# A change to a kernel

A Trainium2 kernel in Tile. Each change is traced through the code before it is run; then its result is given, and at the end why.

## The inputs

The reference program's inputs, by name, type and shape:

~~~text
x: float32 [8, 2048, 256]
adj: int32 [2048, 2048]
L0_gnn_Wq: float32 [256, 256]
L0_gnn_bq: float32 [256]
L0_gnn_Wk: float32 [256, 256]
L0_gnn_bk: float32 [256]
L0_gnn_Wv: float32 [256, 256]
L0_gnn_bv: float32 [256]
L0_gnn_Wo: float32 [256, 256]
L0_gnn_bo: float32 [256]
L0_gnn_gamma: float32 [256]
L0_gnn_beta: float32 [256]
L1_gnn_W: float32 [256, 256]
L1_gnn_a: float32 [128]
~~~

## The kernel

This version passes the check below.

~~~python
from contextlib import ExitStack
import concourse.bass as bass
import concourse.tile as tile
from concourse import mybir
from concourse.masks import make_identity
from concourse._compat import with_exitstack
F32 = mybir.dt.float32
BF16 = mybir.dt.bfloat16
I32 = mybir.dt.int32
FP8 = mybir.dt.float8e5
AF = mybir.ActivationFunctionType
ALU = mybir.AluOpType
PSUM = bass.MemoryType.PSUM
P = 128
EPS = 1e-5
GONE = -float(2**53)
NEG_MAX = -3.0e38
EDGE = 80.0
FULL = 57344.0
def bcast(ap, axis, n):
    ap = ap.unsqueeze(axis)
    shape = list(ap.shape)
    shape[axis] = n
    return ap.broadcast_to(shape)
def mean_rstd(nc, small, mv, n, tag):
    rstd = small.tile([P, n], F32, tag=tag, name=tag)
    nc.vector.tensor_scalar(rstd, mv[:, :, 1], EPS, None, ALU.add)
    nc.scalar.activation(rstd, rstd, AF.Sqrt)
    nc.vector.reciprocal(rstd, rstd)
    return rstd
def row_stats(nc, small, mv, row):
    st = small.tile([P, 6], F32, tag="st", name="st")
    nc.vector.bn_stats(st, row)
    nc.vector.bn_aggr(mv, st)
@with_exitstack
def layers(
    ctx, tc, x, adj, Wq, bq, Wk, bk, Wv, bv, Wo, bo, gamma, beta, W, a, x1, out, ident, dram, verdict
):
    nc = tc.nc
    B, N, F = x.shape
    H = 4
    DH = F // H
    QB = 512
    HALF = 2 * QB
    NQB = N // QB
    NKT = N // P
    NCH = N // 256
    NT = QB // P
    FC = F // P
    const = ctx.enter_context(tc.tile_pool(name="const_l", bufs=1))
    big = ctx.enter_context(tc.tile_pool(name="big", bufs=2))
    small = ctx.enter_context(tc.tile_pool(name="small", bufs=2))
    psum = ctx.enter_context(tc.tile_pool(name="psum", bufs=1, space=PSUM))
    ctx.enter_context(tc.manual_schedule())
    rest, used = [], [0]
    def pair(dtype=F32):
        n = QB if dtype == F32 else 2 * QB
        return psum.tile([P, 2, n], dtype, tag="big", name="big", bufs=3)
    def aux(dtype=F32):
        used[0] += 1
        return rest[0][:, 1, :] if rest else pair(dtype)[:, 0, :]
    def heads_tile(name, tag, bufs=2):
        return big.tile([P, 2, QB], F32, tag=tag, name=name, bufs=bufs)
    def load(rows, blk):
        xb = big.tile([P, NT, F], F32, tag="x", name="x", bufs=3)
        nc.sync.dma_start(xb, rows[blk * QB : (blk + 1) * QB, :].rearrange("(t p) f -> p t f", p=P))
        return xb
    def ahead(rows):
        coming = load(rows, 0)
        for blk in range(NQB):
            xb = coming
            if blk + 1 < NQB:
                coming = load(rows, blk + 1)
            yield xb
    power = const.tile([P, 1], F32, tag="power", name="power")
    nc.vector.memset(power, -0.5)
    def norms():
        rstd = small.tile([P, NKT], F32, tag="rstd", name="rstd", bufs=3)
        off = small.tile([P, NKT], F32, tag="off", name="off", bufs=3)
        return rstd, off
    def roots(mv, rstd, off, of):
        nc.gpsimd.tensor_scalar(rstd[:, of], mv[:, of, 1], EPS, None, ALU.add)
        nc.gpsimd.tensor_tensor(rstd[:, of], rstd[:, of], power.broadcast_to([P, of.stop - of.start]), ALU.pow)
        nc.gpsimd.tensor_scalar(off[:, of], mv[:, of, 0], -1.0, None, ALU.mult)
        nc.gpsimd.tensor_tensor(off[:, of], off[:, of], rstd[:, of], ALU.mult)
    def normal(xb, blk, two, norm):
        rstd, off = norm
        hs = []
        for t in (2 * two, 2 * two + 1):
            n = blk * NT + t
            h = big.tile([P, F], F32, tag="h", name="h", bufs=3)
            nc.scalar.activation(
                h, xb[:, t, :], AF.Relu, scale=rstd[:, n : n + 1], bias=off[:, n : n + 1]
            )
            hs.append(h)
        return hs
    def narrow(to, lhsT, rhs, start, stop):
        for j in range(0, P, 32):
            nc.tensor.matmul(to[j : j + 32], lhsT[:, j : j + 32], rhs, start=start, stop=stop)
    def flip(to, tile):
        nc.tensor.transpose(to, tile, ident)
    def turn(hs, two, hT):
        ps = aux().rearrange("p (t c r) -> p c t r", t=2, c=FC)
        for u in range(2):
            for c in range(FC):
                flip(ps[:, c, u, :], hs[u][:, c * P : (c + 1) * P])
        nc.scalar.copy(
            hT[:, :, two * 256 : (two + 1) * 256].rearrange("p c (t r) -> p c t r", t=2), ps
        )
    def block_turned(xb, blk, norm, hT):
        hs = normal(xb, blk, 0, norm)
        yield True
        turn(hs, 0, hT)
        hs = normal(xb, blk, 1, norm)
        yield
        turn(hs, 1, hT)
        yield
    def sides(rhs, two, hT):
        ps = aux().rearrange("p (t f) -> p t f", t=2)
        for u in range(2):
            t = 2 * two + u
            for ic in range(FC):
                narrow(
                    ps[:, u, :],
                    hT[:, ic, t * P : (t + 1) * P],
                    rhs[:, ic, :],
                    start=(ic == 0),
                    stop=(ic == FC - 1),
                )
        return ps
    aside = []
    quiet = []
    here = [-3]
    def tick():
        moved = False
        for steps_of in list(quiet):
            got = next(steps_of, quiet)
            if got is quiet:
                quiet.remove(steps_of)
            moved = moved or got is not False
        return moved
    def advance():
        moved = tick()
        for steps_of in list(aside):
            got = next(steps_of, aside)
            if got is aside:
                aside.remove(steps_of)
            moved = moved or got is not False
            if got is None:
                if here[0] < 0:
                    aside.append(aside.pop(aside.index(steps_of)))
                break
        return moved
    def drain(until=lambda: False):
        while not until() and advance():
            pass
    limit = const.tile([P, NQB, NKT, QB], FP8, tag="limit", name="limit")
    below = const.tile([P, NQB, 2 * NT], I32, tag="below", name="below")
    made = []
    identb = const.tile([P, P], BF16, tag="identb", name="identb")
    nc.vector.tensor_copy(identb, ident)
    ones = const.tile([P, 32], F32, tag="ones", name="ones")
    nc.vector.memset(ones, 1.0)
    adj_in = [big.tile([P, 1024], I32, tag="kv", name="adj_in", bufs=12) for _ in range(3)]
    masks = big.tile([P, 2, 1024], BF16, tag="kv", name="masks", bufs=12)
    def make_limit(qb):
        parts = [(t, half) for t in range(NT) for half in range(2)]
        def fetch(k):
            t, half = parts[k]
            q0 = qb * QB + t * P
            raw = adj_in[(qb * len(parts) + k) % 3]
            nc.sync.dma_start(raw, adj[q0 : q0 + P, half * 1024 : (half + 1) * 1024])
            return raw
        def cast(k):
            m = masks[:, k % 2, :]
            nc.scalar.copy(m, raws[k])
            nc.vector.tensor_reduce(
                below[:, qb, k : k + 1], raws[k], mybir.AxisListType.X, ALU.min
            )
            return m
        raws = [fetch(k) for k in range(3)]
        yield True
        m = cast(0)
        yield True
        for k, (t, half) in enumerate(parts):
            if k + 3 < len(parts):
                raws.append(fetch(k + 3))
            ps = aux(BF16).rearrange("p (k q) -> p k q", q=P)
            for j in range(8):
                nc.tensor.transpose(ps[:, j, :], m[:, j * P : (j + 1) * P], identb)
            nc.vector.tensor_scalar(
                limit[:, qb, half * 8 : (half + 1) * 8, t * P : (t + 1) * P],
                ps, 0.0, 0.5, ALU.not_equal, ALU.subtract, saturate=False,
            )
            if k + 1 < len(parts):
                m = cast(k + 1)
            else:
                made.append(qb)
            yield
    def other_limits():
        for qb in range(1, NQB):
            yield from make_limit(qb)
    qkv, norm_of = {}, {}
    TURN = (1, NCH - 2, 2 * NCH - 2, 3 * NCH + 1)
    def first_of(b):
        return (b - 1) * NQB * NCH
    def block(b, blk, xb, turned, qs, ks, vs):
        def due(*slots):
            return b == 0 or here[0] >= first_of(b) + slots[blk]
        while not due(*TURN):
            yield False
        hT = big.tile([P, FC, QB], F32, tag="hT", name="hT", bufs=1)
        yield from block_turned(xb, blk, norm_of[b], hT)
        turned.append(blk)
        while b == 1 and len(made) < NQB:
            yield False
        for name in ("qkv" if blk == 2 else "kvq"):
            while not due(*{
                "k": (0, 0, 3 * NCH - 1, 3 * NCH + 1),
                "v": (0, 0, 3 * NCH + 1, 3 * NCH + 3),
                "q": (NCH - 2, 2 * NCH - 2, 3 * NCH - 2, 4 * NCH - 2),
            }[name]):
                yield False
            if name == "v":
                r = big.tile([P, NT, F], F32, tag="kv", name="v", bufs=12)
                for two in range(NT // 2):
                    nc.scalar.copy(r[:, 2 * two : 2 * two + 2, :], sides(wT["v"], two, hT))
                    if two == 1:
                        vs.append(r)
                    yield
                continue
            if name == "q":
                r = big.tile([P, FC, QB], F32, tag="q", name="qT", bufs=4)
            else:
                r = big.tile([P, FC, QB], F32, tag="kv", name="kT", bufs=12)
            for oc in range(FC):
                ps = aux()
                for ic in range(FC):
                    narrow(
                        ps,
                        wT[name][:, ic, oc * P : (oc + 1) * P],
                        hT[:, ic, :],
                        start=(ic == 0),
                        stop=(ic == FC - 1),
                    )
                nc.scalar.activation(
                    r[:, oc, :], ps, AF.Identity, bias=bcol[name][:, oc : oc + 1], scale=PART[name]
                )
                if oc == FC - 1:
                    (qs if name == "q" else ks).append(r)
                yield
    def batch(b):
        qkv[b] = ([], [], [])
        rstd, off = norm_of[b] = norms()
        mv = small.tile([P, NKT, 2], F32, tag="mv", name="mv", bufs=1)
        ready, turned = [], []
        def slot():
            n = here[0]
            while b and here[0] < n + 1:
                yield False
        def statistics():
            for blk in range(NQB):
                while (
                    here[0] < first_of(b) + TURN[blk] - 2 or len(turned) < blk
                    if b
                    else blk > len(turned) + 1
                ):
                    yield False
                xb = load(x[b], blk)
                yield True
                yield from slot()
                for t in range(NT):
                    row_stats(nc, small, mv[:, blk * NT + t, :], xb[:, t, :])
                    if b and t % 2:
                        yield True
                roots(mv, rstd, off, slice(blk * NT, (blk + 1) * NT))
                yield from slot()
                ready.append(xb)
        quiet.append(statistics())
        for blk in range(NQB):
            while len(ready) <= blk:
                yield False
            yield from block(b, blk, ready[blk], turned, *qkv[b])
    first_batch, first_limit = batch(0), make_limit(0)
    next(first_batch)
    for _ in range(2):
        next(quiet[0])
    PART = {"q": 0.5 / EDGE, "k": 1.0}
    wT = {}
    for name, w in (("q", Wq), ("k", Wk), ("v", Wv), ("o", Wo)):
        raw = big.tile([P, FC, F], F32, tag="c", name="w_raw")
        nc.sync.dma_start(raw, w.rearrange("(c p) f -> p c f", p=P))
        if name == "k":
            next(first_limit)
        if name == "o":
            got = big.tile([P, FC, F], F32, tag="c", name="w_halves")
            for oc in range(FC):
                nc.vector.tensor_copy(
                    got[:, oc, :].rearrange("p (s h d) -> p h s d", s=2, h=H),
                    raw[:, oc, :].rearrange("p (h s d) -> p h s d", s=2, h=H),
                )
            raw = got
        wT[name] = const.tile([P, FC, F], F32, tag=f"w{name}", name=f"w{name}")
        for ic in range(FC):
            ps = aux()[:, :F]
            for oc in range(FC):
                nc.tensor.transpose(
                    ps[:, oc * P : (oc + 1) * P], raw[:, oc, ic * P : (ic + 1) * P], ident
                )
            nc.scalar.copy(wT[name][:, ic, :], ps)
    bcol = {}
    for name, v in (("q", bq), ("k", bk)):
        bcol[name] = const.tile([P, FC], F32, tag=f"b{name}", name=f"b{name}")
        nc.sync.dma_start(bcol[name], v.rearrange("(c p) -> p c", p=P))
    nc.scalar.mul(bcol["q"], bcol["q"], PART["q"])
    brow = {}
    for name, v in (("o", bo), ("gamma", gamma), ("beta", beta)):
        brow[name] = const.tile([P, F], F32, tag=f"r{name}", name=f"r{name}")
        nc.sync.dma_start(brow[name], v.partition_broadcast(P))
    bv_col = small.tile([P, 2], F32, tag="bv", name="bv", bufs=1)
    for s in range(2):
        for h in range(H):
            f0 = h * DH + 32 * s
            nc.sync.dma_start(bv_col[32 * h : 32 * h + 32, s : s + 1], bv[f0 : f0 + 32].unsqueeze(1))
    spread_bv = big.tile([P, 2, P], F32, tag="h", name="spread_bv", bufs=3)
    nc.vector.tensor_copy(spread_bv, bcast(bv_col, 2, P))
    def bias():
        ps = aux()[:, :F]
        for s in range(2):
            nc.tensor.matmul(
                ps, spread_bv[:, s, :], wT["o"][:, s, :], start=(s == 0), stop=(s == 1)
            )
        nc.vector.scalar_tensor_tensor(brow["o"], ps, float(NCH), brow["o"], ALU.mult, ALU.add)
        yield
    def scores(qb, kt, hp, qs, ks):
        ps = pair()
        for hh in range(2):
            own = slice(hh * DH, (hh + 1) * DH)
            nc.tensor.matmul(
                ps[:, hh, :],
                ks[kt // NT][own, hp, (kt % NT) * P : (kt % NT + 1) * P],
                qs[qb][own, hp, :],
                start=True,
                stop=True,
            )
        e = heads_tile("E", "E", 10)
        nc.vector.scalar_tensor_tensor(
            e, ps, -0.5, bcast(limit[:, qb, kt, :], 1, 2), ALU.max, ALU.min
        )
        return e
    def exponential(e):
        nc.scalar.activation(e, e, AF.Exp, scale=0.25 * EDGE)
    def weigh(kt, part, es, vs, both, first):
        for h in range(H):
            mine = slice(h * DH + 32 * part, h * DH + 32 * part + 32)
            nc.tensor.matmul(
                both[32 * h : 32 * h + 32, part, :],
                vs[kt // NT][:, kt % NT, mine],
                es[h // 2][:, h % 2, :],
                start=first,
                stop=not first,
            )
    def add_up(es, sums):
        for h in range(H):
            nc.tensor.matmul(
                sums[32 * h : 32 * h + 32, :], ones, es[h // 2][:, h % 2, :], start=True, stop=True
            )
    def divide(sums):
        s = big.tile([P, QB], F32, tag="s", name="s", bufs=1)
        nc.scalar.copy(s, sums)
        got = small.tile([P, 16], F32, tag="sum", name="sum")
        nc.sync.dma_start(got, s[0:P:32, :].rearrange("h (j i) -> h j i", i=16))
        return got
    def spread(got):
        nc.vector.reciprocal(got, got)
        held = dram.tile([H, QB], F32, tag="inv", name="inv", bufs=3)
        nc.sync.dma_start(held.rearrange("h (j i) -> (h j) i", i=16), got)
        r = big.tile([P, QB], F32, tag="r", name="r", bufs=1)
        for h in range(H):
            nc.sync.dma_start(r[32 * h : 32 * h + 32, :], held[h, :].partition_broadcast(32))
        return r
    def accumulate(acc, both, r, first):
        to = acc if first else heads_tile("c", "c")
        for part in range(2):
            nc.vector.tensor_tensor(to[:, part, :], both[:, part, :], r, ALU.mult)
        if not first:
            nc.gpsimd.tensor_tensor(acc, acc, to, ALU.add)
    def finish(b, qb, acc):
        rstd, off = norm_of[b]
        xb = load(x[b], qb)
        n = here[0]
        while here[0] < n + 1:
            yield False
        yield True
        o = big.tile([P, NT, F], F32, tag="o", name="o")
        for t in range(NT):
            i = qb * NT + t
            nc.scalar.activation(
                o[:, t, :], xb[:, t, :], AF.Relu, scale=rstd[:, i : i + 1], bias=off[:, i : i + 1]
            )
        nc.gpsimd.tensor_tensor(o, o, bcast(brow["o"], 1, NT), ALU.add)
        yield True
        while here[0] < n + 2:
            yield False
        mv = small.tile([P, NT, 2], F32, tag="mv2", name="mv2")
        for two in range(NT // 2):
            ps = aux().rearrange("p (t f) -> p t f", t=2)
            for u in range(2):
                t = 2 * two + u
                for part in range(2):
                    narrow(
                        ps[:, u, :],
                        acc[:, part, t * P : (t + 1) * P],
                        wT["o"][:, part, :],
                        start=(part == 0),
                        stop=(part == 1),
                    )
            mine = o[:, 2 * two : 2 * two + 2, :]
            nc.vector.tensor_tensor(mine, mine, ps, ALU.add)
        yield
        for t in range(NT):
            row_stats(nc, small, mv[:, t, :], o[:, t, :])
        rstd2 = small.tile([P, NT], F32, tag="rstd2", name="rstd2")
        off2 = small.tile([P, NT], F32, tag="off2", name="off2")
        roots(mv, rstd2, off2, slice(0, NT))
        yield True
        n = here[0]
        while here[0] < n + 1:
            yield False
        for t in range(NT):
            nc.scalar.activation(
                o[:, t, :], o[:, t, :], AF.Identity,
                scale=rstd2[:, t : t + 1], bias=off2[:, t : t + 1],
            )
            if t == 1:
                yield True
        for k in range(3):
            if k == 1:
                xb = load(x[b], qb)
            yield True
            n = here[0]
            while here[0] < n + 1:
                yield False
            more = (bcast(brow["gamma"], 1, NT), bcast(brow["beta"], 1, NT), xb)[k]
            nc.gpsimd.tensor_tensor(o, o, more, ALU.add if k else ALU.mult)
        nc.gpsimd.dma_start(
            x1[b][qb * QB : (qb + 1) * QB, :].rearrange("(t p) f -> p t f", p=P), o
        )
        yield True
        n = here[0]
        while here[0] < n + 1:
            yield False
        for t in range(NT):
            row_stats(nc, small, moments[:, b, qb * NT + t, :], o[:, t, :])
        yield True
    shared = {}
    moments = const.tile([P, B, NKT, 2], F32, tag="moments", name="moments")
    least = const.tile([P, B, H], F32, tag="least", name="least")
    spans = const.tile([P, B, 2 * H], F32, tag="spans", name="spans")
    def sources_of(W, a):
        w = const.tile([P, FC, F], F32, tag="wq", name="w")
        nc.sync.dma_start(w, W.rearrange("(c p) f -> p c f", p=P))
        a_sb = big.tile([P, 4, DH], F32, tag="h", name="a", bufs=3)[:, :2, :]
        nc.sync.dma_start(a_sb, a.rearrange("(s d) -> s d", s=2).partition_broadcast(P))
        yield True
        wa = const.tile([P, FC, 32], F32, tag="wa", name="wa")
        nc.gpsimd.memset(wa, 0.0)
        for ic in range(FC):
            for s in range(2):
                prod = big.tile([P, H, DH], F32, tag="h", name="prod", bufs=3)
                nc.gpsimd.tensor_tensor(
                    prod, w[:, ic, :].rearrange("p (h d) -> p h d", h=H), bcast(a_sb[:, s, :], 1, H), ALU.mult
                )
                yield True
                nc.vector.tensor_reduce(
                    wa[:, ic, H * s : H * s + H], prod, mybir.AxisListType.X, ALU.add
                )
        shared["w"], shared["wa"] = w, wa
    def preparation(b):
        w, wa = shared["w"], shared["wa"]
        rstd, off = norms()
        roots(moments[:, b], rstd, off, slice(0, NKT))
        norm = rstd, off
        yield True
        er = const.tile([P, NQB, P], F32, tag="wv", name="er")
        hTs = []
        for blk, xb in enumerate(ahead(x1[b])):
            if blk == 0:
                yield True
            hT = big.tile([P, FC, QB], F32, tag="kv", name="hT1", bufs=12)
            yield from block_turned(xb, blk, norm, hT)
            ps = aux()[:, :P]
            for ic in range(FC):
                for c in range(NT):
                    nc.tensor.matmul(
                        ps[32 * c : 32 * c + 32, :],
                        wa[:, ic, :],
                        hT[:, ic, c * P : (c + 1) * P],
                        start=(ic == 0),
                        stop=(ic == FC - 1),
                    )
            nc.scalar.copy(er[:, blk, :], ps)
            hTs.append(hT)
            yield
        ends = small.tile([P, 2], F32, tag="ends", name="ends")
        nc.vector.tensor_reduce(ends[:, 0:1], er, mybir.AxisListType.XY, ALU.max)
        nc.vector.tensor_reduce(ends[:, 1:2], er, mybir.AxisListType.XY, ALU.min)
        held = dram.tile([2 * H, NQB, NT, P], F32, tag=f"er{b}", name=f"er{b}")
        for c in range(NT):
            nc.sync.dma_start(held[:, :, c, :], er[32 * c : 32 * c + 2 * H, :, :])
        bounds = dram.tile([P, 2], F32, tag=f"ends{b}", name=f"ends{b}")
        nc.sync.dma_start(bounds, ends)
        gm = big.tile([P, P, 2], F32, tag="h", name="gm", bufs=3)
        nc.sync.dma_start(
            gm.rearrange("p k s -> p (k s)"), bounds.rearrange("k s -> (k s)").partition_broadcast(P)
        )
        for _ in range(3):
            yield True
        top = small.tile([P, 2 * H], F32, tag="top", name="top")
        low = small.tile([P, 2 * H], F32, tag="bottom", name="bottom")
        each = gm.rearrange("p (c k) s -> p s k c", k=32)
        nc.vector.tensor_reduce(top, each[:, 0, : 2 * H, :], mybir.AxisListType.X, ALU.max)
        nc.vector.tensor_reduce(low, each[:, 1, : 2 * H, :], mybir.AxisListType.X, ALU.min)
        off_s = small.tile([P, H], F32, tag="off_s", name="off_s")
        nc.scalar.activation(off_s, top[:, :H], AF.Copy, scale=-0.8)
        off_d = small.tile([P, H], F32, tag="off_d", name="off_d")
        nc.scalar.activation(off_d, top[:, H:], AF.Copy, scale=-1.0)
        nc.gpsimd.tensor_tensor(spans[:, b, :], top, low, ALU.subtract)
        nc.gpsimd.tensor_tensor(least[:, b, :], top[:, :H], low[:, H:], ALU.add)
        yield True
        ps = aux().rearrange("p (b k) -> p b k", k=P)
        for blk in range(NQB):
            flip(ps[:, blk, :], er[:, blk, :])
        ed = ps.rearrange("p b (c k) -> p (b c) k", k=32)[:, :, H : 2 * H]
        far = small.tile([P, NKT, H], F32, tag="far", name="far")
        nc.vector.scalar_tensor_tensor(far, ed, -0.8, bcast(off_s, 1, NKT), ALU.mult, ALU.add)
        logs = small.tile([P, NKT // 2, 2, H], F32, tag="logs", name="logs", bufs=1)
        nc.vector.tensor_tensor(
            logs.rearrange("p n s h -> p (n s) h"), ed, bcast(off_d, 1, NKT), ALU.add
        )
        yield
        quot = small.tile([P, NKT // 2, H], F32, tag="quot", name="quot")
        nc.gpsimd.tensor_tensor(quot, logs[:, :, 0, :], logs[:, :, 1, :], ALU.subtract)
        nc.scalar.activation(far, far, AF.Exp)
        share = small.tile([P, NKT // 2, 2, H], F32, tag="share", name="share")
        nc.scalar.activation(share, logs, AF.Exp)
        yield True
        nc.scalar.activation(quot, quot, AF.Exp)
        for_sums = big.tile([P, NKT // 2, H, 32], F32, tag="o", name="for_sums")
        nc.scalar.copy(for_sums, bcast(share[:, :, 1, :], 3, 32))
        yield True
        while b == 0 and here[0] < (B - 1) * NQB * NCH + 3 * NCH + 4:
            yield False
        qn = []
        flat = share.rearrange("p n s h -> p (n s) h")
        for blk in range(NQB):
            q = big.tile([P, NT, F], F32, tag="kv", name="qn", bufs=12)
            for two in range(2):
                ps = sides(w, two, hTs[blk])
                n = blk * NT + 2 * two
                nc.vector.tensor_tensor(
                    q[:, 2 * two : 2 * two + 2, :].rearrange("p t (h d) -> p (t h) d", h=H),
                    ps.rearrange("p t (h d) -> p (t h) d", h=H),
                    bcast(flat[:, n : n + 2, :].rearrange("p t h -> p (t h)"), 2, DH),
                    ALU.mult,
                )
                if two == 1:
                    qn.append(q)
                if blk == NQB - 1 and two == 1:
                    shared[b] = qn, held, off_s, far, quot, for_sums
                yield
    def fill(qb):
        while here[0] < (B - 1) * NQB * NCH + qb * NCH + NCH - 1:
            yield False
        for two in range(NKT // 2):
            mine = limit[:, qb, 2 * two : 2 * two + 2, :]
            nc.scalar.activation(mine, mine, AF.Relu, scale=2.0 * FULL, saturate=False)
            yield True
    def last_batch():
        yield from batch(B - 1)
        yield from sources_of(W, a)
        yield from preparation(0)
    steps = [(b, qb, c) for b in range(B) for qb in range(NQB) for c in range(NCH)]
    aside += [first_batch, first_limit]
    for _ in range(6):
        advance()
    aside.append(bias())
    accs = {}
    def prepared(step):
        b, qb, c = step
        drain(lambda: qb in made and b in qkv and len(qkv[b][1]) > c // 2 and len(qkv[b][0]) > qb)
        qs, ks, _ = qkv[b]
        tiles = [[scores(qb, 2 * c + k, hp, qs, ks) for hp in range(2)] for k in range(2)]
        for e in tiles[0]:
            exponential(e)
        yield tiles
        for e in tiles[1]:
            exponential(e)
        added = []
        for hp in range(2):
            both = heads_tile("add", "add")
            nc.gpsimd.tensor_tensor(both, tiles[0][hp], tiles[1][hp], ALU.add)
            added.append(both)
        yield added
    weights = {}
    for n in range(-2, len(steps)):
        here[0] = n
        if n >= 0:
            b, qb, c = steps[n]
            if n == 0:
                aside.append(other_limits())
            b1 = 1 if n == 1 else b + 2 if (qb, c) == (NQB - 1, NCH - 2) else B
            if b1 < B:
                aside.append(batch(b1) if b1 + 1 < B else last_batch())
            if b == B - 1 and c == NCH - 2:
                aside.append(fill(qb))
            drain(lambda: len(qkv[b][2]) > c // 2)
            both = psum.tile([P, 2, QB], F32, tag="both", name="both")
            def contexts(k):
                for part in range(2):
                    weigh(2 * c + k, part, weights[n][0][k], qkv[b][2], both, k == 0)
            contexts(0)
        used[0] = 0
        advance()
        coming = prepared(steps[n + 2]) if n + 2 < len(steps) else iter(())
        weights[n + 2] = [next(coming, None)]
        inside = -1 <= n < len(steps) - 1
        if inside:
            sums = pair()[:, 0, :]
            add_up(weights[n + 1][1], sums)
            got = divide(sums)
        weights[n + 2].append(next(coming, None))
        if n >= 0:
            contexts(1)
            if c == 0:
                accs[qb] = heads_tile("acc", "acc")
            accumulate(accs[qb], both, r, c == 0)
            weights.pop(n)
            if c == NCH - 1:
                quiet.append(finish(b, qb, accs[qb]))
        if inside:
            r = spread(got)
        if n < NQB * NCH or used[0] == 0 or qb == NQB - 1 or qb == 0 and c < NCH // 2:
            advance()
        else:
            tick()
    inverse_most = const.tile([P, 4 * B], F32, tag="most", name="most")
    def sources(held, hp, half):
        es = []
        for hh in range(2):
            e = big.tile([P, HALF], F32, tag="add", name="es")
            nc.sync.dma_start(
                e,
                held[2 * hp + hh, 2 * half : 2 * half + 2, :, :]
                .rearrange("b c p -> (b c p)")
                .partition_broadcast(P),
            )
            es.append(e)
        return es
    def nears(es, hp, off_s):
        got = []
        for hh in range(2):
            h = 2 * hp + hh
            near = places[hh]
            nc.scalar.activation(
                near.rearrange("p b q -> p (b q)"), es[hh], AF.Exp, scale=0.8, bias=off_s[:, h : h + 1]
            )
            got.append(near)
        return got
    def clipped(jt, hp, half, near, far):
        got = []
        for hh in range(2):
            h = 2 * hp + hh
            e = heads_tile("e", "E", 10)
            nc.vector.scalar_tensor_tensor(
                e, near[hh], far[:, jt, h : h + 1], limit[:, 2 * half : 2 * half + 2, jt, :],
                ALU.max, ALU.min,
            )
            got.append(e)
        return got
    def weigh_rows(jt, hp, es, qn, acc):
        for blk in range(2):
            for q in range(4):
                nc.tensor.matmul(
                    acc[32 * q : 32 * q + 32, blk, :],
                    qn[jt // NT][:, jt % NT, hp * P + 32 * q : hp * P + 32 * q + 32],
                    es[q // 2][:, blk, :],
                    start=(jt == 0),
                    stop=(jt == NKT - 1),
                )
    def add_up_rows(m, hp, parts, for_sums, den):
        for k, ts in enumerate(parts):
            for q in range(4):
                nc.tensor.matmul(
                    den[32 * q : 32 * q + 32, :],
                    for_sums[:, m, 2 * hp + q // 2, :],
                    ts[q // 2][:, q % 2, :],
                    start=(m == 0 and k == 0),
                    stop=(m == NKT // 2 - 1 and k + 1 == len(parts)),
                )
    def mine(to, blk, hp):
        return to[blk * QB : (blk + 1) * QB, hp * P : (hp + 1) * P].rearrange("(t p) f -> p t f", p=P)
    def ending(k, cT, dT):
        b, hp, half = passes[k]
        xs = big.tile([P, 2, NT, P], F32, tag="acc", name="xh")
        for blk in range(2):
            nc.sync.dma_start(xs[:, blk, :, :], mine(x1[b], 2 * half + blk, hp))
        yield True
        ps = aux().rearrange("p (c k) -> p c k", c=NT)
        for c in range(NT):
            flip(ps[:, c, :], dT[:, c * P : (c + 1) * P])
        r = small.tile([P, 2, NT, 2], F32, tag="inverse", name="inverse")
        nc.vector.reciprocal(r, ps.rearrange("p c (h b k) -> p b c h k", h=2, b=2)[:, :, :, :, 0])
        nc.vector.tensor_reduce(
            inverse_most[:, k : k + 1], r.rearrange("p b c h -> p (b c h)"), mybir.AxisListType.X, ALU.max
        )
        yield
        for blk in range(2):
            ps = aux().rearrange("p (t f) -> p t f", t=NT)
            for t in range(NT):
                flip(ps[:, t, :], cT[:, blk, t * P : (t + 1) * P])
            both = big.tile([P, 2, NT, P], F32, tag="c", name="z")
            z, low = both[:, 0, :, :], both[:, 1, :, :]
            nc.vector.tensor_tensor(
                z.rearrange("p t (h d) -> p (t h) d", h=2),
                ps.rearrange("p t (h d) -> p (t h) d", h=2),
                bcast(r[:, blk, :, :].rearrange("p c h -> p (c h)"), 2, DH),
                ALU.mult,
            )
            yield
            xh = xs[:, blk, :, :]
            nc.scalar.activation(low, z, AF.Relu, scale=-1.0)
            nc.scalar.activation(low, low, AF.Exp, scale=-1.0)
            nc.scalar.activation(z, z, AF.Relu)
            nc.scalar.activation(xh, xh, AF.Copy, bias=-1.0)
            yield True
            nc.gpsimd.tensor_tensor(z, z, low, ALU.add)
            nc.gpsimd.tensor_tensor(xh, xh, z, ALU.add)
            yield True
            nc.sync.dma_start(mine(out[b], 2 * half + blk, hp), xh)
    LAG = 2
    places = [pair() for _ in range(3)]
    rest.append(places[2])
    passes = [(b, hp, half) for b in range(B) for hp in range(2) for half in range(2)]
    rounds = [(k, jt) for k in range(len(passes)) for jt in range(NKT)]
    drain(lambda: 0 in shared)
    following, near = {0: sources(shared[0][1], 0, 0)}, []
    def begun(k, jt):
        b, hp, half = passes[k]
        if jt == 0:
            near[:] = nears(following.pop(k), hp, shared[b][2])
        return clipped(jt, hp, half, near, shared[b][3])
    ready = [begun(*rounds[0]), begun(*rounds[1])]
    due, ts, acc, den = [], None, None, None
    for s, (k, jt) in enumerate(rounds):
        here[0] = len(steps) + s // 4
        b, hp, half = passes[k]
        qn, held, off_s, far, quot, for_sums = shared[b]
        if s + 2 < len(rounds):
            ready.append(begun(*rounds[s + 2]))
        now = ready.pop(0)
        if jt == 0:
            acc = psum.tile([P, 2, QB], F32, tag="both", name="acc1")
            if hp == half == 0 and b + 1 < B:
                aside.append(preparation(b + 1))
        if jt == (2 if k % 4 < 3 else 8) and k + 1 < len(passes):
            b1, hp1, half1 = passes[k + 1]
            drain(lambda: b1 in shared)
            following[k + 1] = sources(shared[b1][1], hp1, half1)
        weigh_rows(jt, hp, now, qn, acc)
        if jt % 2 == 0:
            ts = []
            for hh in range(2):
                t = heads_tile("t", "q", 4)
                h = 2 * hp + hh
                nc.scalar.activation(t, now[hh], AF.Copy, scale=quot[:, jt // 2, h : h + 1])
                ts.append(t)
        elif jt + 1 < NKT:
            for hh in range(2):
                nc.gpsimd.tensor_tensor(ts[hh], ts[hh], now[hh], ALU.add)
            due.append((s + LAG, jt // 2, [ts]))
        else:
            cT = big.tile([P, 2, QB], F32, tag="hT", name="cT", bufs=1)
            for blk in range(2):
                nc.scalar.copy(cT[:, blk, :], acc[:, blk, :])
            due.append((s, jt // 2, [ts, now]))
        while due and due[0][0] <= s:
            _, m, parts = due.pop(0)
            if m == 0:
                den = rest[0][:, 0, :]
            add_up_rows(m, hp, parts, for_sums, den)
        if jt == NKT - 1:
            dT = const.tile([P, QB], F32, tag="wk", name="dT")
            nc.scalar.copy(dT, den)
            aside.insert(0, ending(k, cT, dT))
        if jt != NKT - 3:
            advance()
    drain()
    bad = small.tile([P, 4], F32, tag="bad", name="bad", bufs=1)
    worst = small.tile([P, 4], F32, tag="worst", name="worst", bufs=1)
    nc.vector.tensor_reduce(worst[:, 0:1], spans, mybir.AxisListType.XY, ALU.max)
    nc.vector.tensor_reduce(worst[:, 1:2], least, mybir.AxisListType.XY, ALU.min)
    nc.vector.tensor_reduce(worst[:, 2:3], inverse_most, mybir.AxisListType.X, ALU.max)
    lowest = small.tile([P, 1], I32, tag="lowest", name="lowest", bufs=1)
    nc.vector.tensor_reduce(lowest, below, mybir.AxisListType.XY, ALU.min)
    nc.vector.tensor_copy(worst[:, 3:4], lowest)
    for k, (bound, op) in enumerate(
        ((60.0, ALU.is_gt), (-12.0, ALU.is_lt), (1e26, ALU.is_gt), (0.0, ALU.is_lt))
    ):
        nc.vector.tensor_scalar(bad[:, k : k + 1], worst[:, k : k + 1], bound, None, op)
    ps = aux()
    nc.tensor.matmul(ps[:1, :4], ones[:, 0:1], bad, start=True, stop=True)
    total = small.tile([1, 1], F32, tag="total", name="total", bufs=1)
    nc.vector.tensor_reduce(total, ps[:1, :4], mybir.AxisListType.X, ALU.add)
    nc.vector.tensor_scalar(verdict, total, 0.0, None, ALU.is_gt)
@with_exitstack
def gat_layer(ctx, tc, x1, adj, W, a, out, ident):
    nc = tc.nc
    B, N, F = out.shape
    H = 4
    D = F // H
    BLK = 512
    NB = N // BLK
    NT = BLK // P
    NI = N // P
    FC = F // P
    const = ctx.enter_context(tc.tile_pool(name="a_const", bufs=1))
    rows = ctx.enter_context(tc.tile_pool(name="a_rows", bufs=5))
    wide = ctx.enter_context(tc.tile_pool(name="a_wide", bufs=3))
    work = ctx.enter_context(tc.tile_pool(name="a_work", bufs=2))
    small = ctx.enter_context(tc.tile_pool(name="a_small", bufs=4))
    ps_big = ctx.enter_context(tc.tile_pool(name="a_ps_big", bufs=2, space=PSUM))
    ps_pj = ctx.enter_context(tc.tile_pool(name="a_ps_pj", bufs=1, space=PSUM))
    ps_o = ctx.enter_context(tc.tile_pool(name="a_ps_o", bufs=2, space=PSUM))
    def load_x(b, blk):
        xb = rows.tile([P, NT, F], F32, tag="x", name="x")
        nc.sync.dma_start(
            xb, x1[b][blk * BLK : (blk + 1) * BLK, :].rearrange("(t p) f -> p t f", p=P)
        )
        return xb
    first = [load_x(0, blk) for blk in range(NB)]
    w_sb = const.tile([P, FC, F], F32, tag="w", name="w")
    nc.sync.dma_start(w_sb, W.rearrange("(c p) f -> p c f", p=P))
    a_src = const.tile([P, 2], F32, tag="a_src", name="a_src")
    nc.vector.memset(a_src, 0.0)
    a_col = const.tile([P, 1], F32, tag="a_col", name="a_col")
    for hh in range(2):
        own = slice(hh * D, (hh + 1) * D)
        nc.sync.dma_start(a_src[own, hh : hh + 1], a[:D].unsqueeze(1))
        nc.sync.dma_start(a_col[own, :], a[D:].unsqueeze(1))
    a_dst = const.tile([P, P], F32, tag="a_dst", name="a_dst")
    nc.vector.tensor_copy(a_dst, a_col.broadcast_to([P, P]))
    mask = []
    for i in range(NI):
        raw = wide.tile([P, N], I32, tag="wide", name="adj_in")
        nc.sync.dma_start(raw, adj[i * P : (i + 1) * P, :])
        m = const.tile([P, N], BF16, tag=f"mask{i}", name=f"mask{i}")
        nc.vector.tensor_scalar(m, raw, 0.0, GONE, ALU.is_le, ALU.mult)
        mask.append(m)
    def pj():
        return ps_pj.tile([P, 1024], F32, tag="pj", name="pj")
    def project(xb):
        mv = small.tile([P, NT, 2], F32, tag="mv", name="mv", bufs=2)
        for t in range(NT):
            row_stats(nc, small, mv[:, t, :], xb[:, t, :])
        rstd = mean_rstd(nc, small, mv, NT, "rstd")
        ps = pj().rearrange("p (c f) -> p c f", c=2)
        for t in range(NT):
            h = work.tile([P, F], F32, tag="h", name="h")
            nc.vector.tensor_scalar(h, xb[:, t, :], mv[:, t, 0:1], 0.0, ALU.subtract, ALU.max)
            nc.scalar.activation(h, h, AF.Copy, scale=rstd[:, t : t + 1])
            for c in range(FC):
                nc.tensor.transpose(
                    ps[:, c, t * P : (t + 1) * P], h[:, c * P : (c + 1) * P], ident
                )
        hT = work.tile([P, FC, BLK], F32, tag="hT", name="hT", bufs=1)
        nc.scalar.copy(hT, ps)
        ps = pj().rearrange("p (t f) -> p t f", t=NT)
        for t in range(NT):
            for ic in range(FC):
                nc.tensor.matmul(
                    ps[:, t, :],
                    hT[:, ic, t * P : (t + 1) * P],
                    w_sb[:, ic, :],
                    start=(ic == 0),
                    stop=(ic == FC - 1),
                )
        qn = rows.tile([P, NT, F], F32, tag="qn", name="qn", bufs=7)
        nc.vector.tensor_copy(qn, ps)
        ps = pj().rearrange("p (c f) -> p c f", c=2)
        for oc in range(FC):
            for ic in range(FC):
                nc.tensor.matmul(
                    ps[:, oc, :],
                    w_sb[:, ic, oc * P : (oc + 1) * P],
                    hT[:, ic, :],
                    start=(ic == 0),
                    stop=(ic == FC - 1),
                )
        qT = rows.tile([P, FC, BLK], F32, tag="qT", name="qT", bufs=4)
        nc.scalar.copy(qT, ps)
        ps = pj()[:, : NT * H].rearrange("p (t h) -> p t h", h=H)
        for t in range(NT):
            for oc in range(FC):
                nc.tensor.matmul(
                    ps[:, t, 2 * oc : 2 * oc + 2],
                    qT[:, oc, t * P : (t + 1) * P],
                    a_src,
                    start=True,
                    stop=True,
                )
        es = small.tile([P, NT, H], F32, tag="es", name="es", bufs=8)
        nc.vector.tensor_scalar(es, ps, 0.8, None, ALU.mult)
        return xb, qn, qT, es
    def destinations(h, blocks):
        own = slice((h % 2) * D, (h % 2 + 1) * D)
        ed = work.tile([P, N], F32, tag="ed", name="ed")
        ed02 = work.tile([P, N], F32, tag="ed02", name="ed02")
        for two in range(NB // 2):
            ps = pj()
            for k in range(2):
                nc.tensor.matmul(
                    ps[:, k * BLK : (k + 1) * BLK],
                    a_dst[own, :],
                    blocks[2 * two + k][2][own, h // 2, :],
                    start=True,
                    stop=True,
                )
            cols = slice(two * 1024, (two + 1) * 1024)
            nc.vector.tensor_copy(ed[:, cols], ps)
            nc.scalar.activation(ed02[:, cols], ps, AF.Copy, scale=0.2)
        return ed, ed02
    def attend(h, i, ed, ed02, blocks):
        es = blocks[i // NT][3]
        e = wide.tile([P, N], F32, tag="wide", name="e")
        nc.vector.scalar_tensor_tensor(
            e, ed, es[:, i % NT, h : h + 1], ed02, ALU.add, ALU.max
        )
        top = small.tile([P, 1], F32, tag="top", name="top")
        nc.vector.tensor_tensor_reduce(
            e, e, mask[i], 1.0, NEG_MAX, ALU.add, ALU.max, top
        )
        nc.vector.tensor_scalar(top, top, -1.0, None, ALU.mult)
        return e, top
    def exponentials(e, top):
        den = small.tile([P, 1], F32, tag="den", name="den")
        nc.scalar.activation(e, e, AF.Exp, bias=top, accum_out=den)
        return den
    def turn(e):
        eT = []
        for half in range(2):
            ps = ps_big.tile([P, 8, P], F32, tag="eT", name="eT_ps")
            for k in range(8):
                j = half * 8 + k
                nc.tensor.transpose(ps[:, k, :], e[:, j * P : (j + 1) * P], ident)
            t = wide.tile([P, 8, P], F32, tag="eT", name="eT")
            nc.scalar.copy(t, ps)
            eT.append(t)
        return eT
    def weigh(h, eT, blocks):
        ps = ps_o.tile([P, D], F32, tag="o", name="o_ps")
        for j in range(NI):
            nc.tensor.matmul(
                ps,
                eT[j // 8][:, j % 8, :],
                blocks[j // NT][1][:, j % NT, h * D : (h + 1) * D],
                start=(j == 0),
                stop=(j == NI - 1),
            )
        return ps
    def finish(b, h, i, ps, den, blocks):
        r = small.tile([P, 1], F32, tag="r", name="r")
        nc.vector.reciprocal(r, den)
        lo = small.tile([P, D], F32, tag="lo", name="lo", bufs=2)
        hi = small.tile([P, D], F32, tag="hi", name="hi", bufs=2)
        nc.vector.tensor_scalar(lo, ps, r, 0.0, ALU.mult, ALU.min)
        nc.vector.tensor_scalar(hi, ps, r, 0.0, ALU.mult, ALU.max)
        nc.scalar.activation(lo, lo, AF.Exp)
        nc.gpsimd.tensor_scalar(lo, lo, -1.0, None, ALU.add)
        nc.gpsimd.tensor_tensor(hi, hi, lo, ALU.add)
        xb = blocks[i // NT][0]
        mine = xb[:, i % NT, h * D : (h + 1) * D]
        nc.gpsimd.tensor_tensor(mine, mine, hi, ALU.add)
        if h == H - 1 and i % NT == NT - 1:
            blk = i // NT
            nc.gpsimd.dma_start(
                out[b, blk * BLK : (blk + 1) * BLK, :].rearrange("(t p) f -> p t f", p=P), xb
            )
    blocks = [project(xb) for xb in first]
    steps = [(h, i) for h in range(H) for i in range(NI)]
    last = len(steps) - 1
    for b in range(B):
        eds = {0: destinations(0, blocks)}
        e, top = attend(*steps[0], *eds[0], blocks)
        den = exponentials(e, top)
        weighed = None
        following = []
        for n, (h, i) in enumerate(steps):
            if n < last:
                h1, i1 = steps[n + 1]
                e1, top1 = attend(h1, i1, *eds[h1], blocks)
            eT = turn(e)
            if n < last:
                den1 = exponentials(e1, top1)
            if n:
                finish(b, *steps[n - 1], *weighed, blocks)
            weighed = weigh(h, eT, blocks), den
            if i == NI // 2 and h + 1 < H:
                eds[h + 1] = destinations(h + 1, blocks)
            if h == H - 1 and i in (5, 9, 13) and b + 1 < B:
                following.append(project(load_x(b + 1, len(following))))
            e, den = e1, den1
        finish(b, *steps[last], *weighed, blocks)
        if b + 1 < B:
            following.append(project(load_x(b + 1, len(following))))
        blocks = following
@with_exitstack
def adj_preln_kernel(
    ctx: ExitStack,
    tc: tile.TileContext,
    x, adj, Wq, bq, Wk, bk, Wv, bv, Wo, bo, gamma, beta, W, a, out,
):
    nc = tc.nc
    B, N, F = x.shape
    const = ctx.enter_context(tc.tile_pool(name="const", bufs=1))
    dram = ctx.enter_context(tc.tile_pool(name="dram", bufs=1, space=bass.MemoryType.DRAM))
    ident = const.tile([P, P], F32, tag="ident", name="ident")
    make_identity(nc, ident)
    x1 = [dram.tile([N, F], F32, tag=f"x1_{b}", name=f"x1_{b}") for b in range(B)]
    verdict = const.tile([1, 1], I32, tag="verdict", name="verdict")
    layers(
        tc, x, adj, Wq, bq, Wk, bk, Wv, bv, Wo, bo, gamma, beta, W, a, x1, out, ident, dram, verdict
    )
    with tc.If(nc.values_load(verdict, min_val=0, max_val=1) != 0):
        gat_layer(tc, x1, adj, W, a, out, ident)
_INS = [
    "x", "adj", "L0_gnn_Wq", "L0_gnn_bq", "L0_gnn_Wk", "L0_gnn_bk", "L0_gnn_Wv", "L0_gnn_bv",
    "L0_gnn_Wo", "L0_gnn_bo", "L0_gnn_gamma", "L0_gnn_beta", "L1_gnn_W", "L1_gnn_a",
]
_OUTS = [((8, 2048, 256), "float32")]
def kernel(**inputs):
    import numpy as _np
    import concourse.bacc as _bacc
    import concourse.tile as _tile
    from concourse import mybir as _mybir
    from concourse.bass_utils import run_bass_kernel_spmd as _run
    nc = _bacc.Bacc("TRN2", target_bir_lowering=False, num_devices=1)
    arrays, args = {}, []
    for name in _INS:
        v = _np.ascontiguousarray(inputs[name])
        arrays[f"in_{name}_dram"] = v
        args.append(
            nc.dram_tensor(
                f"in_{name}_dram", v.shape, _mybir.dt.from_np(v.dtype), kind="ExternalInput"
            ).ap()
        )
    for i, (shape, dtype) in enumerate(_OUTS):
        dt = _mybir.dt.from_np(_np.dtype(dtype))
        args.append(nc.dram_tensor(f"out_{i}_dram", shape, dt, kind="ExternalOutput").ap())
    with _tile.TileContext(nc) as tc:
        adj_preln_kernel(tc, *args)
    r = _run(nc, [arrays], core_ids=[0])
    got = tuple(r.results[0][f"out_{i}_dram"] for i in range(len(_OUTS)))
    return got[0]
~~~

## The check

Each version is built for the chip and then run in the instruction-level simulator with its race detector on. The run must end, and the outputs must be finite and agree with the reference within bounds. A version can fail by a data race, a semaphore race, a deadlock, NaN or inf, wrong values, a read of memory that it has not written, or a refusal by the build. The simulator fills memory that was never written with NaN and refuses most reads of bytes that still belong to an earlier tile. Tile gives a tile its slot at its first write; tiles of one tag take their slots in the order in which the code first writes them, while other ready work may be reordered; a deadlock over slots is found when the kernel is built. The race detector takes semaphore waits and drains, with what follows from them, as order. Queue order serves between TensorE's matmuls and transposes, except in the row-tile case below; on another engine it does not order a compute instruction's write after an earlier compute instruction's read, whatever the distance. It also counts as data races, when nothing orders them, two engines on one PSUM bank and 32-partition quadrant, reads included; two matmuls from different row tiles of one tiling mode into one bank and quadrant; and two Pool instructions in which different Q7 cores both read or both write the same 16 partitions, the cores being counted from each operand's start partition. A wait on an engine's compute instruction covers its earlier compute instructions. Most reads of SBUF or PSUM bytes last written under another tensor's name are refused, padding included.

## Change 1, to the kernel above

~~~diff
--- before.py
+++ after.py
@@ -56,6 +56,8 @@
     def pair(dtype=F32):
         n = QB if dtype == F32 else 2 * QB
         return psum.tile([P, 2, n], dtype, tag="big", name="big", bufs=3)
+    def banks(name):
+        return [psum.tile([P, QB], F32, tag=f"both{k}", name=name) for k in range(2)]
     def aux(dtype=F32):
         used[0] += 1
         return rest[0][:, 1, :] if rest else pair(dtype)[:, 0, :]
@@ -139,8 +141,8 @@
                 quiet.remove(steps_of)
             moved = moved or got is not False
         return moved
-    def advance():
-        moved = tick()
+    def advance(all_of=True):
+        moved = all_of and tick()
         for steps_of in list(aside):
             got = next(steps_of, aside)
             if got is aside:
@@ -271,8 +273,6 @@
                 yield from slot()
                 for t in range(NT):
                     row_stats(nc, small, mv[:, blk * NT + t, :], xb[:, t, :])
-                    if b and t % 2:
-                        yield True
                 roots(mv, rstd, off, slice(blk * NT, (blk + 1) * NT))
                 yield from slot()
                 ready.append(xb)
@@ -354,7 +354,7 @@
         for h in range(H):
             mine = slice(h * DH + 32 * part, h * DH + 32 * part + 32)
             nc.tensor.matmul(
-                both[32 * h : 32 * h + 32, part, :],
+                both[part][32 * h : 32 * h + 32, :],
                 vs[kt // NT][:, kt % NT, mine],
                 es[h // 2][:, h % 2, :],
                 start=first,
@@ -382,7 +382,7 @@
     def accumulate(acc, both, r, first):
         to = acc if first else heads_tile("c", "c")
         for part in range(2):
-            nc.vector.tensor_tensor(to[:, part, :], both[:, part, :], r, ALU.mult)
+            nc.vector.tensor_tensor(to[:, part, :], both[part], r, ALU.mult)
         if not first:
             nc.gpsimd.tensor_tensor(acc, acc, to, ALU.add)
     def finish(b, qb, acc):
@@ -400,7 +400,7 @@
             )
         nc.gpsimd.tensor_tensor(o, o, bcast(brow["o"], 1, NT), ALU.add)
         yield True
-        while here[0] < n + 2:
+        while here[0] < n + 3:
             yield False
         mv = small.tile([P, NT, 2], F32, tag="mv2", name="mv2")
         for two in range(NT // 2):
@@ -432,8 +432,6 @@
                 o[:, t, :], o[:, t, :], AF.Identity,
                 scale=rstd2[:, t : t + 1], bias=off2[:, t : t + 1],
             )
-            if t == 1:
-                yield True
         for k in range(3):
             if k == 1:
                 xb = load(x[b], qb)
@@ -615,13 +613,13 @@
             if b == B - 1 and c == NCH - 2:
                 aside.append(fill(qb))
             drain(lambda: len(qkv[b][2]) > c // 2)
-            both = psum.tile([P, 2, QB], F32, tag="both", name="both")
+            both = banks("both")
             def contexts(k):
                 for part in range(2):
                     weigh(2 * c + k, part, weights[n][0][k], qkv[b][2], both, k == 0)
             contexts(0)
         used[0] = 0
-        advance()
+        advance(n < 0)
         coming = prepared(steps[n + 2]) if n + 2 < len(steps) else iter(())
         weights[n + 2] = [next(coming, None)]
         inside = -1 <= n < len(steps) - 1
@@ -682,7 +680,7 @@
         for blk in range(2):
             for q in range(4):
                 nc.tensor.matmul(
-                    acc[32 * q : 32 * q + 32, blk, :],
+                    acc[blk][32 * q : 32 * q + 32, :],
                     qn[jt // NT][:, jt % NT, hp * P + 32 * q : hp * P + 32 * q + 32],
                     es[q // 2][:, blk, :],
                     start=(jt == 0),
@@ -760,7 +758,7 @@
             ready.append(begun(*rounds[s + 2]))
         now = ready.pop(0)
         if jt == 0:
-            acc = psum.tile([P, 2, QB], F32, tag="both", name="acc1")
+            acc = banks("acc1")
             if hp == half == 0 and b + 1 < B:
                 aside.append(preparation(b + 1))
         if jt == (2 if k % 4 < 3 else 8) and k + 1 < len(passes):
@@ -782,7 +780,7 @@
         else:
             cT = big.tile([P, 2, QB], F32, tag="hT", name="cT", bufs=1)
             for blk in range(2):
-                nc.scalar.copy(cT[:, blk, :], acc[:, blk, :])
+                nc.scalar.copy(cT[:, blk, :], acc[blk])
             due.append((s, jt // 2, [ts, now]))
         while due and due[0][0] <= s:
             _, m, parts = due.pop(0)
~~~

### Trace

1. Hunks in order.
 - `banks(name)`: two one-bank PSUM tiles, tags `both0` and `both1`, pool `bufs=1`. They replace the two-bank tag `both`.
 - `advance(all_of=True)`: `tick()` is skipped when false.
 - `statistics`: the `yield True` between pairs of `row_stats` is removed.
 - `weigh`, `accumulate`: index `both[part]`.
 - `finish`: gate `n + 2` becomes `n + 3`, and the yield at `t == 1` goes.
 - Main loop: `both = banks("both")`, and the first `advance` becomes `advance(n < 0)`.
 - Passes: `acc = banks("acc1")`, with `acc[blk]` in `weigh_rows` and in the copy to `cT`.

2. PSUM space. `big` is 3 × 2 banks = 6, and `both0` plus `both1` add 2, so 8 of 8 as before. Each [P, 512] F32 tile is 2048 bytes, one bank.

3. Operands. `both[part][32 * h : 32 * h + 32, :]` is 32 partitions × 512 columns, the same shape as the old slice. `start=first` clears only that bank and quadrant, by the Trainium skill's PSUM page. Within one bank, `h` selects separate quadrants. The contraction takes all 128 rows of `vs` and `es`, so no second row tile appears. `nc.vector.tensor_tensor(to[:, part, :], both[part], r, ALU.mult)` has one PSUM input, which is legal.

4. Could the next step's `contexts(0)` overwrite a bank still being read? `both0` of step n+1 takes its slot at the first matmul, after `accumulate` of step n in program order, and the release covers the Vector read. The same holds for `acc1` and the ScalarE copies. This split is sound, and finer than before.

5. How often do `quiet` generators now run? For n ≥ 0, `advance(n < 0)` does no tick. The end of a step does one, through `advance()` or `tick()`. The drains call nothing when their condition already holds. So the rate falls from two ticks a step to one.

6. Does `statistics` still arrive in time? With m = n − first_of(b), block 0: load at m = −1, slot wait at 0, `row_stats` at 1, `ready` at 2. Block 3: load at 23, `ready` at 26, against TURN 25. Its q is due at 30, and `prepared` at m = 30 first needs only block 0. No list index runs dry; the gates in `block` only delay later work.

7. `finish` by hand, appended at step s (c = 7), one tick per step:
 - s: load `x`.
 - s+1: `yield True`.
 - s+2: `o` is first written by the Relu.
 - s+3: the matmuls.
 - s+4: `row_stats`, `roots`.
 - s+5: takes `n`, yields False.
 - s+6: Identity, then `yield True`.
 - s+7: waits.
 - s+8: multiply by gamma, second load.
 - s+10: add beta.
 - s+12: add `xb`, store to `x1`.
 - s+14: the last `row_stats` on `o`.

 So `o` lives from s+2 to s+14. With two ticks a step it lived from the second tick of s+1 to the first tick of s+9.

8. A new `finish` is appended every NCH = 8 steps. Formerly the old `o` was last read in the first tick of s+9 and the next was first written in the second tick of that step, so one was alive at a time. Now the next `o` is written at s+10 while the earlier is needed to s+14, so two are alive. Tag `o` in pool `big` has the default `bufs=2`, so two alone fit.

9. Who else uses tag `o`? `for_sums = big.tile([P, NKT // 2, H, 32], F32, tag="o", name="for_sums")` in `preparation`. `preparation(0)` runs inside `last_batch()` during batch 7's steps, and its `for_sums` is read by `add_up_rows` only in the rounds, after the main loop. It therefore holds one slot through the rest of that loop.

10. When is it written? Batch 7's last q ends at step 222, and `sources_of` starts at 223. `preparation(0)` starts at the end of 225, and its blocks run from 226 to about 235. The bounds, the three `yield True` and the transposes put `for_sums` at roughly 238 to 242. It must in any case come before `shared[0]`, which `drain(lambda: 0 in shared)` demands before the rounds.

11. The `o` tiles around it: `finish` appended at 223 holds 225–237; at 231, 233–245; at 239, 241–253; at 247, 249–261. With `for_sums` written near 240 beside the 233–245 tile, both slots are taken. At 241 the Relu into the new `o` needs a slot that opens only after the `row_stats` of step 245. If `for_sums` comes a little after 241, it is itself the third tile. In either case the tile of 249 again overlaps 241–253 with `for_sums` held, so the exact step does not matter.

12. Can the waiting Relu be satisfied while other work proceeds? It sits on ScalarE in the order written, under `manual_schedule`. ScalarE is a strict FIFO in the Trainium skill's architecture of engine queues. Behind it are the `exponential(e)` calls and `nc.scalar.copy(s, sums)` of steps 242 to 245. The release needs the Vector `row_stats` of step 245. On Vector, ahead of it stand `accumulate` and `spread` of steps 242 onward, which need `got` from `divide`, hence `s` from the blocked ScalarE. The Pool adds of steps 243 and 245 likewise follow `accumulate`'s Pool adds. The cycle closes: ScalarE waits for Vector, and Vector waits for ScalarE.

13. Tag `x`, briefly, `bufs=3`: at step 231 a second load (to 235) and a first load (to 233) are both alive beside `preparation(0)`'s block 2, and at 232 block 3 is loaded. That is four alive in written order. Block 2 is finished at the end of 232 by work that does not need the new load, so this wait may clear. It is tight rather than certainly fatal.

14. Weighing: the bank split looks sound, values and operands are unchanged, and no unordered access was found. The halved ticking stretches `finish` past the 8-step period, so two `o` tiles and the held `for_sums` compete for two slots, with the release behind the waiting instruction. The remaining doubt is how freely the builder may reorder under `manual_schedule`. The forecast is a slot deadlock, reported at build.

Verdict before the run: it deadlocks (chance of passing: 6 in 100).

### Result

The version deadlocked.

~~~text
DeadlockException: Deadlock detected!
Tile for_sums_23311 (needed by I-23312, InstTensorCopy from kernel.py::548) is waiting for a slot of tag 'o' of pool 'big' (bufs=2); all of that tag's slots are held by o_22598, o_23304.
Tile big_23432 (needed by I-23433, InstMatmult from kernel.py::339) is waiting for a slot of tag 'big' (without tag= or offset=, a tile's tag is its name) of pool 'psum' (bufs=3); all of that tag's slots are held by big_23348, big_23384, big_23402.
If the tiles on a line above must be live at the same time, raise bufs= for their tag or give some of them another tag.
  line 1058, in kernel: with _tile.TileContext(nc) as tc:
~~~

## Trying a fix

Step 11 found it, in its second case: `for_sums_23311` is the third tile of tag 'o' (`bufs=2`), behind `o_22598` and `o_23304`. Waiting `big_23432` is likely a consequence. Each `n + 1` gate after `yield True` costs two steps at one tick a step; dropping those gates restores one.

~~~diff
--- before.py
+++ after.py
@@ -425,7 +425,4 @@
         roots(mv, rstd2, off2, slice(0, NT))
         yield True
-        n = here[0]
-        while here[0] < n + 1:
-            yield False
         for t in range(NT):
             nc.scalar.activation(
@@ -437,7 +434,4 @@
                 xb = load(x[b], qb)
             yield True
-            n = here[0]
-            while here[0] < n + 1:
-                yield False
             more = (bcast(brow["gamma"], 1, NT), bcast(brow["beta"], 1, NT), xb)[k]
             nc.gpsimd.tensor_tensor(o, o, more, ALU.add if k else ALU.mult)
@@ -446,7 +440,4 @@
         )
         yield True
-        n = here[0]
-        while here[0] < n + 1:
-            yield False
         for t in range(NT):
             row_stats(nc, small, moments[:, b, qb * NT + t, :], o[:, t, :])
~~~

In the main loop `o` now lives from s+2 to s+9 and the next starts at s+10, so one `o` and `for_sums` fit two slots. In the rounds the last `o` ends about round 15, before the next `for_sums` near round 28. Tag `x` needs at most three: two from `ahead`, one from `finish`. No space is added. A hidden later wait remains the risk; a pass is likely. Chance of passing: 85 in 100.

The patched version passed the check.

The run confirms that dropping the gates removes the slot deadlock and that no other fault then shows in the check; the patched version was not run on a chip. It cures the fault and adds no order. It gives up waits that kept stages of `finish` in different steps: in the rounds they now follow a round apart. Ticking `quiet` twice again would likely serve, but takes back part of the change. The three hunks were not tested singly.

## Why change 1 failed

The rule is from the message and the code: `bufs=2` allows two live tiles of a tag, and `for_sums` keeps one slot until the passes that read it end. The passing kernel ticked `quiet` twice a step, so one `finish` tile was alive at a time and the other slot stayed free.

On a chip. The build stops while the instructions are being ordered, so no program exists and nothing reaches a chip.

The trace in hindsight. Steps 7 to 11 decided it, and the cause is right: s+2 to s+14 recounts exactly. Step 6's times for block 0 do not hold for batch 1: `batch(1)` is appended only at `n == 1`, which is m = 1, so its block 0 cannot load at m = −1. Nothing here turns on that.

Step 10 is false in "from 226 to about 235": block 3 ends at step 237, since from step 228 the end-of-step call only ticks when the first `advance` used `aux`. Its range "238 to 242" holds, and the recount gives 241. Of step 11's two branches the second occurred: `for_sums` is written just after the new `o`. Its end of 261 for the tile of 249 is false: the main loop stops at step 255, and by the gates that tile's last `row_stats` would come in round 12, where `here[0]` is 259. The overlap that it argues from holds.

Step 12 described the waiter as the Relu; the message has the `for_sums` copy, also ScalarE work. Its "Pool adds of steps 243 and 245" is false for 245 by step 7's own count: the tile of 233–245 has its last Pool adds at 241 (beta) and 243 (`xb`), and at 245 only the Vector `row_stats`. What it says of `accumulate` is false for step 242, whose `r` comes from the `divide` of step 241, ahead of the waiting copy; the cycle closes through `spread` of step 242. Step 14's doubt about reordering is settled for this build: it did not escape the cycle.

Step 13's four `x` tiles are not in the message. In the patched version the second load lives 229 to 231, so three remain at 232.

To carry over. When a change cuts how often staged generators are ticked, recount in steps the lifetime of every tile they hold across yields. Compare it with the interval between new generators, and count every other tile under the same tag against `bufs`. A count above `bufs` in written order deadlocks only where the release depends on work held behind the waiting write.
